# A change to a kernel

A Trainium2 kernel in raw Bass. Each change is traced through the code before it is run; then its result is given, and at the end why.

## The kernel

This version passes the check below. Parts that the changes do not touch are left out, as marked.

~~~python
from contextlib import ExitStack
import concourse.bass as bass
from concourse import mybir
ALU = mybir.AluOpType
ACT = mybir.ActivationFunctionType
AX = mybir.AxisListType
F32 = mybir.dt.float32
F32R = mybir.dt.float32r
F16 = mybir.dt.float16
BF16 = mybir.dt.bfloat16
P = 128
EPS = 1e-5
HEADS = 16
LAG = 3
DMA = 16
def at_least(eng, sem, value):
    if isinstance(value, int) and value <= 0:
        return
    eng.wait_ge(sem, value)
def xattn_ffn(nc, x, ctx, norm_g, norm_b, tnorm_g, tnorm_b, Wq, bq, Wk, bk, Wv, bv,
              U1, V1, b1, U2, V2, b2, out):
    B, T, D = x.shape
    N, L = ctx.shape[1], ctx.shape[2]
    HD = D // HEADS
    RANK, F = V1.shape
    assert D == 512 and RANK == P and HD == 32
    DC, LC, FC = D // P, L // P, F // P
    TB = 512
    TT = TB // P
    BLOCKS = B * T // TB
    PER_B = T // TB
    G = HEADS // 4
    J = 4
    KS = 3 * HD + 2
    VW = HD + 1
    HALF = HEADS // 2
    SCALE = float(HD) ** -0.5
    xf = x.rearrange("b t d -> (b t) d")
    of = out.rearrange("b t d -> (b t) d")
    with ExitStack() as stack:
        def sb(name, shape, dt=F32):
            return stack.enter_context(nc.sbuf_tensor(name, shape, dt))
        def psum(name):
            return stack.enter_context(nc.psum_tensor(name, [P, 512], F32))
        def sem(name):
            return stack.enter_context(nc.semaphore(name))
        wq = sb("wq", [P, 2, DC, D], F32R)
        u1 = sb("u1", [P, 2, DC, RANK], F32R)
        v1 = sb("v1", [P, 2, F], F32R)
        u2 = sb("u2", [P, 2, FC, RANK], F32R)
        v2 = sb("v2", [P, 2, D], F32R)
        bqs = sb("bqs", [P, DC])
        b1s = sb("b1s", [P, FC])
        q_bias = sb("q_bias", [P, DC])
# ... lines 55 to 69 stand in the diff
        kbd = sb("kbd", [P, G, J * N], F32R)
        vs = sb("vs", [N, HEADS, 3, VW], BF16)
# ... lines 72 to 81 stand in the diff
        pair = [psum(f"pair{i}") for i in range(2)]
        sc = [psum(f"sc{i}") for i in range(2)]
        dv = [psum(f"dv{i}") for i in range(4)]
        k_dram = nc.dram_tensor("k_dram", (2, P, G, B, N), F32, kind="Internal").ap()
        v_dram = nc.dram_tensor("v_dram", (B, N, HEADS * 3 * VW), BF16, kind="Internal").ap()
# ... lines 87 to 96 left out
        u1_raw = stage(DC, RANK, P)
        u2_raw = stage(FC, RANK, P)
        v1_raw = x1[:, :, :].rearrange("p t d -> p (t d)")
# ... lines 100 to 111 stand in the diff
        ks_in = sem("ks_in"); kbd_in = sem("kbd_in"); vs_in = sem("vs_in")
        q_in = sem("q_in"); m_in = sem("m_in")
        consts = sem("consts"); cleared = sem("cleared"); const_step = sem("const_step")
        setup_pe = sem("setup_pe"); setup_dve = sem("setup_dve"); setup_step = sem("setup_step")
# ... lines 116 to 133 stand in the diff
        Q_DMAS, K_DMAS, KBD_DMAS = 3 * J, 3 * J, J
        class Turn:
            def __init__(self, k, has_next=True, has_x=True):
                self.k, self.has_next, self.has_x = k, has_next, has_x
                if has_next:
                    p0 = PROLOGUE_PAIR + 14 * k
                    self.q, self.t2, self.pu1, self.pu2, self.t1 = p0, p0 + 4, p0 + 8, p0 + 9, p0 + 10
# ... lines 141 to 149 stand in the diff
        last = Turn(BLOCKS - 1, has_next=False, has_x=False)
        def run(eng, body):
            body(first)
# ... lines 153 to 156 left out
        T1_FIRST, Q_FIRST, T1_SECOND = 0, 4, 8
        block = stack.enter_context(nc.Block())
        @block.sync
        def _(sp):
            def tokens(ap, j):
                return ap[bass.ds(j * TB, TB), :].rearrange("(t p) d -> p t d", p=P)
# ... lines 163 to 173 left out
            def stack_q():
                for row, part in ((0, qh), (HD, ql), (2 * HD, qh)):
                    for j in range(J):
                        sp.dma_start(qs[row:row + HD, j].bitcast(F32),
                                     part[HD * j:HD * (j + 1)].bitcast(F32)).then_inc(q_in, DMA)
            def stack_max():
                for part in range(2):
# ... lines 181 to 187 stand in the diff
                sp.dma_start(dst, src).then_inc(vec_in, DMA)
            sp.dma_start(wq_raw, Wq.rearrange("(c p) n -> p c n", p=P)).then_inc(wq_in, DMA)
# ... lines 190 to 196 stand in the diff
            sp.dma_start(v1_raw, V1).then_inc(v1_in, DMA)
            for g in range(G):
# ... lines 199 to 246 stand in the diff
            def three(o, w, m, first_pass, last_pass, names=None):
                pe.matmul(o, w(0), m(0), start=first_pass, stop=False)
                pe.matmul(o, w(0), m(1), start=False, stop=False)
                return pe.matmul(o, w(1), m(0), start=False, stop=last_pass)
            def pair_bank(use, u):
                at_least(pe, pair_lo, use - 1)
                return pair[u % 2]
            def dv_bank(use, u):
# ... lines 255 to 261 stand in the diff
                    bank = pair_bank(use + c, c)
# ... lines 263 to 277 stand in the diff
                pe.matmul(bank[:, 0:J * N], qh[:, g, P * tt:P * (tt + 1)], kbd[:, g, :],
                          start=True, stop=True).then_inc(dv_full, 1)
            def turn_max(use, blk):
                pe.wait_ge(m_lo, blk + 1)
                at_least(pe, dv_free, use - 3)
# ... lines 283 to 297 stand in the diff
                for b in range(B):
                    mm = pe.transpose(dv[c][:, N * b:N * (b + 1)], c_nrm[:, b, P * c:P * (c + 1)], ident[0:N, 0:N])
                mm.then_inc(setup_pe, 1)
            pe.wait_ge(wq_in, DMA)
            pe.wait_ge(vec_in, DMA * 7)
            for g in range(G):
                for c in range(DC):
                    mm = pe.matmul(dv[3][:, g:g + 1], wq_raw[:, c, P * g:P * (g + 1)], nb[:, c:c + 1],
                                   start=(c == 0), stop=(c == DC - 1))
            mm.then_inc(setup_pe, 1)
            pe.wait_ge(wkv_in, DMA * 2)
            pe.wait_ge(setup_dve, LC)
            for g in range(G):
                for c in range(LC):
# ... lines 312 to 329 stand in the diff
            for s in range(TT * G):
                max_pass(0, s)
            pe.wait_ge(norm1, TT * 2)
            turn_x(T1_SECOND)
# ... lines 334 to 347 stand in the diff
                        bank = dv_bank(t.pv + u, u)
                        if t is not first and u == 0:
                            pe.wait_ge(vs_in, DMA * k)
                        for hh in range(HALF):
                            h = HALF * half + hh
                            if tt == 0:
                                pe.wait_ge(pl_odd if h % 2 else pl_even, HALF * k + h // 2 + 1)
                            o = bank[:, VW * hh:VW * (hh + 1)]
                            w = [pw[0:N, i, TB * h + P * tt:TB * h + P * (tt + 1)] for i in range(2)]
                            terms = [(0, 0), (0, 1), (0, 2), (1, 0), (1, 1)]
# ... lines 358 to 371 stand in the diff
                    pe.wait_ge(pair_hi, t.q + G)
                    pe.wait_ge(kbd_in, DMA * KBD_DMAS * (k + 2))
                for s in range(FC + LAG):
                    if s < FC:
                        bank = sc_bank(t.v1 + s, s)
                        three(bank[:], lambda i: v1[:, i, P * s:P * (s + 1)], lambda i: mid[:, i, :],
                              True, True).then_inc(sc_full, 1)
                        if t.has_next:
                            max_pass(t.sa, s)
                    if s >= LAG:
                        f = s - LAG
# ... lines 383 to 404 stand in the diff
                act.wait_ge(pair_full, use + 1)
                if bias is None:
                    act.activation(o, pair[u % 2][:], ACT.Copy).then_inc(pair_hi, 1)
                else:
                    act.activation(o, pair[u % 2][:], ACT.Identity, bias=bias).then_inc(pair_hi, 1)
# ... lines 410 to 417 left out
            act.wait_ge(setup_dve, LC + 1)
            for g in range(G):
                high(Q_FIRST + g, g, qh[:, g, :], q_bias[:, g:g + 1])
            for c in range(DC):
# ... lines 422 to 456 stand in the diff
                        high(t.t1 + c, c, xt[:, 0, c, :])
            run(act, body)
        @block.vector
        def _(dve):
            def low(use, u, o, hi, bias=None):
                dve.wait_ge(pair_hi, use + 1)
                if bias is None:
                    dve.tensor_tensor(o, pair[u % 2][:], hi.bitcast(F32), ALU.subtract).then_inc(pair_lo, 1)
                else:
                    dve.scalar_tensor_tensor(out=o, in0=pair[u % 2][:], scalar=bias, in1=hi.bitcast(F32),
                                             op0=ALU.add, op1=ALU.subtract).then_inc(pair_lo, 1)
            def stats(src, st, mv, part, done, n):
                for tt in range(TT):
                    ins = dve.bn_stats(st[:, tt, :], src[:, tt, :])
                ins.then_inc(part, 1)
                dve.wait_ge(part, n + 1)
                dve.nop().then_inc(dve_waited, 1)
                for tt in range(TT):
                    ins = dve.bn_aggr(mv[:, tt, :], st[:, tt, :])
                ins.then_inc(done, 1)
# ... lines 477 to 482 left out
            def split_max(blk, use):
                dve.wait_ge(dv_free, use)
                hi, lo = msp[:, :, 0:HEADS], msp[:, :, HEADS:2 * HEADS]
                dve.tensor_copy(hi.bitcast(F32R), mneg).then_inc(m_hi, 1)
                dve.wait_ge(m_hi, blk + 1)
                dve.tensor_tensor(lo.bitcast(F32R), mneg, hi, ALU.subtract).then_inc(m_lo, 1)
# ... lines 489 to 499 stand in the diff
            ins.then_inc(ctx_stats, 1)
            dve.wait_ge(ctx_stats, 1)
            for b in range(B):
                ins = dve.bn_aggr(mv2[0:N, b, :], st2[0:N, b, :])
            ins.then_inc(ctx_stats, 1)
            dve.wait_ge(ctx_coef, 2)
            for b in range(B):
                ins = dve.tensor_scalar(c_nrm[:, b, :], c_raw[:, b, :], mv2[0:N, b, 0:1], ln2[0:N, 1, b:b + 1],
# ... lines 508 to 517 left out
            for c in range(DC):
                ins = dve.tensor_scalar(wq[:, 0, c, :], wq_raw[:, c, :], ng[:, c:c + 1], None, ALU.mult)
            ins.then_inc(wq_hi, 1)
            dve.wait_ge(wq_hi, 1)
            for c in range(DC):
                ins = dve.scalar_tensor_tensor(out=wq[:, 1, c, :], in0=wq_raw[:, c, :], scalar=ng[:, c:c + 1],
                                               in1=wq[:, 0, c, :].bitcast(F32), op0=ALU.mult, op1=ALU.subtract)
# ... lines 525 to 548 stand in the diff
                    part = vs[:, :, i, 0:HD]
                    dve.tensor_copy(part, vf).then_inc(m_red, 1)
                    step += 1
                    dve.wait_ge(m_red, step)
                    if i < 2:
                        dve.tensor_tensor(vf, vf, part, ALU.subtract).then_inc(m_red, 1)
# ... lines 555 to 567 stand in the diff
            for c in range(DC):
# ... lines 569 to 622 stand in the diff
                if t.has_next:
                    save_max(k + 1, t.mt)
# ... lines 625 to 635 stand in the diff
                mean, var = mv1[:, :, 0], mv1[:, :, 1]
                s = LN1_STEPS * n
                pool.nop().then_inc(pool_waited, 1)
                pool.tensor_scalar(ln1[:, 0, :], var, EPS, 1.0, ALU.add, ALU.mult).then_inc(ln1_step, 1)
                pool.wait_ge(ln1_step, s + 1)
                pool.tensor_tensor(ln1[:, 1, :], ln1[:, 0, :], mhalf[:], ALU.pow).then_inc(ln1_step, 1)
                pool.wait_ge(ln1_step, s + 2)
                pool.tensor_tensor(ln1[:, 2, :], var, ln1[:, 1, :], ALU.mult).then_inc(ln1_step, 1)
                pool.wait_ge(ln1_step, s + 3)
                pool.tensor_tensor(ln1[:, 3, :], ln1[:, 2, :], ln1[:, 1, :], ALU.mult).then_inc(ln1_step, 1)
                pool.wait_ge(ln1_step, s + 4)
                pool.nop().then_inc(pool_waited, 1)
                pool.tensor_scalar(ln1[:, 0, :], ln1[:, 3, :], EPS, 1.0, ALU.add, ALU.mult).then_inc(ln1_step, 1)
                pool.wait_ge(ln1_step, s + 5)
                pool.tensor_tensor(ln1[:, 2, :], ln1[:, 0, :], mhalf[:], ALU.pow).then_inc(ln1_step, 1)
                pool.wait_ge(ln1_step, s + 6)
                pool.tensor_tensor(ln1[:, 4, :], ln1[:, 1, :], ln1[:, 2, :], ALU.mult).then_inc(ln1_step, 1)
                pool.wait_ge(ln1_step, s + 7)
                pool.tensor_tensor(ln1[:, 3, :], mean, ln1[:, 4, :], ALU.mult).then_inc(ln1_step, 1)
                pool.wait_ge(ln1_step, s + 8)
                pool.nop().then_inc(pool_waited, 1)
                pool.tensor_scalar(ln1[:, 5, :], ln1[:, 3, :], -1.0, 0.0, ALU.mult, ALU.add).then_inc(ln1_step, 1)
# ... lines 658 to 664 stand in the diff
            pool.wait_ge(const_step, 1)
            pool.affine_select(out=ident[:], in_=ident[:], compare_op=ALU.not_equal, fill=1.0, base=0,
# ... lines 667 to 681 left out
            for n, (w, w_raw) in enumerate(((u1, u1_raw), (v2, v2_raw[:, 0, :]), (u2, u2_raw), (v1, v1_raw))):
                pool.wait_ge(w_hi, n + 1)
                pool.tensor_tensor(w[:, 1], w_raw, w[:, 0].bitcast(F32), ALU.subtract).then_inc(w_lo, 1)
                if n == 1:
                    pool.wait_ge(st1_done, 2)
                    coefficients1(1)
                    pool.wait_ge(pair_full, T1_FIRST + DC)
                    for tt in range(TT):
                        normalise(tt)
# ... lines 691 to 705 stand in the diff
                pool.wait_ge(ln2_step, s + 2)
                pool.tensor_tensor(ln2[:, 2, :], mv2[:, :, 0], ln2[:, 1, :], ALU.mult).then_inc(ln2_step, 1)
# ... lines 708 to 728 stand in the diff
        'L0_ffn_U1', 'L0_ffn_V1', 'L0_ffn_b1', 'L0_ffn_U2', 'L0_ffn_V2', 'L0_ffn_b2']
_CHUNKED = {'L0_xattn_norm_g', 'L0_xattn_norm_b', 'L0_xattn_tnorm_g', 'L0_xattn_tnorm_b', 'L0_xattn_bq',
# ... lines 731 to 750 left out
~~~

## The check

Each version is built for the chip and then run in the instruction-level simulator with its race detector on. The run must end, and the outputs must be finite and agree with the reference within bounds. A version can fail by a data race, a semaphore race, a deadlock, NaN or inf, wrong values, a read of memory that it has not written, or a refusal by the build. The simulator fills memory that was never written with NaN and refuses most reads of bytes that still belong to an earlier tile.

## Change 1, to the kernel above

~~~diff
--- before.py
+++ after.py
@@ -55,15 +55,15 @@
         b2_all = sb("b2_all", [P, D])
         ident = sb("ident", [P, P])
         mhalf = sb("mhalf", [P, TT])
-        xa = sb("xa", [P, TT, D])
         x1 = sb("x1", [P, TT, D])
         xn = sb("xn", [P, TT, D])
         ytmp = sb("ytmp", [P, 2, D])
         xt = sb("xt", [P, 2, DC, TB], F32R)
+        x1t = sb("x1t", [P, 2, DC, TB], F32R)
         qh = sb("qh", [P, G, TB], F32R)
         ql = sb("ql", [P, G, TB])
-        qs = sb("qs", [KS, J, G, TB], F32R)
-        pt = sb("pt", [P, 4, TB])
+        qs = sb("qs", [P, J, G, TB], F32R)
+        pt = xn[0:N]
         pw = sb("pw", [P, 2, HEADS * TB], F16)
         mid = sb("mid", [P, 2, TB], F32R)
         ks = sb("ks", [KS, J, G, N], F32R)
@@ -72,10 +72,10 @@
         st1 = sb("st1", [P, TT, 6])
         mv1 = sb("mv1", [P, TT, 2])
         ln1 = sb("ln1", [P, 6, TT])
-        st2 = ytmp[:, 0, 0:TT * 6].rearrange("p (t s) -> p t s", t=TT)
+        st2 = sb("st2", [P, TT, 6])
         mv2 = sb("mv2", [P, TT, 2])
         ln2 = sb("ln2", [P, 4, TT])
-        rinv = sb("rinv", [P, 2, 2, HALF])
+        rinv = sb("rinv", [P, 2, HALF])
         mneg = ytmp[:, 1, 0:TT * HEADS].rearrange("p (t h) -> p t h", t=TT)
         msp = ytmp[:, 1, TT * HEADS:3 * TT * HEADS].rearrange("p (t h) -> p t h", t=TT)
         mrow = ytmp[0:2 * HEADS, 0, :]
@@ -100,12 +100,13 @@
         qflat = ql[:, :, :].rearrange("p g t -> p (g t)")
         c_raw = qflat[0:N, 0:B * L].rearrange("p (b l) -> p b l", b=B)
         c_nrm = qflat[0:N, B * L:2 * B * L].rearrange("p (b l) -> p b l", b=B)
-        c_t = qflat[:, 2 * B * L:2 * B * L + LC * B * N].rearrange("p (c n) -> p c n", c=LC)
-        kf = pt[:, 0, 0:B * N]
-        k_hl = pt[:, 1, 0:2 * B * N].rearrange("p (i n) -> p i n", i=2)
-        bv_all = pt[0:N, 2, :]
-        ng, nb, tg, tb, bks = (pt[:, 3, 4 * i:4 * i + n] for i, n in enumerate((DC, DC, LC, LC, DC)))
-        xa_in = sem("xa_in"); x1_in = sem("x1_in"); out_done = sem("out_done")
+        c_t = ytmp[:, 1, 0:LC * B * N].rearrange("p (c n) -> p c n", c=LC)
+        vecs = 2 * B * L
+        ng, nb, tg, tb, bks = (qflat[:, vecs + 4 * i:vecs + 4 * i + n] for i, n in enumerate((DC, DC, LC, LC, DC)))
+        kf = ytmp[:, 0, 0:B * N]
+        k_hl = [qs[:, g, 0:2, 0:B * N] for g in range(G)]
+        bv_all = b2_all[0:N, :]
+        x_in = sem("x_in"); x1_in = sem("x1_in"); out_done = sem("out_done")
         ctx_in = sem("ctx_in"); vec_in = sem("vec_in"); row_in = sem("row_in")
         wq_in = sem("wq_in"); wkv_in = sem("wkv_in"); v1_in = sem("v1_in"); ffn_in = sem("ffn_in")
         k_saved = sem("k_saved"); v_saved = sem("v_saved")
@@ -116,18 +117,18 @@
         ctx_stats = sem("ctx_stats"); ctx_coef = sem("ctx_coef")
         w_hi = sem("w_hi"); w_lo = sem("w_lo"); wq_hi = sem("wq_hi"); wq_lo = sem("wq_lo")
         pair_full = sem("pair_full"); pair_hi = sem("pair_hi"); pair_lo = sem("pair_lo")
-        sc_full = sem("sc_full"); sc_free = sem("sc_free")
+        sc_full = sem("sc_full"); sc_done = sem("sc_done")
         dv_full = sem("dv_full"); dv_free = sem("dv_free")
-        exp_done = sem("exp_done"); ph_done = sem("ph_done")
+        ph_odd = sem("ph_odd")
         pl_even = sem("pl_even"); pl_odd = sem("pl_odd")
         st1_part = sem("st1_part"); st1_done = sem("st1_done"); ln1_step = sem("ln1_step")
         norm1 = sem("norm1")
         rinv_done = sem("rinv_done"); x1_sum = sem("x1_sum")
         st2_part = sem("st2_part"); st2_done = sem("st2_done"); ln2_step = sem("ln2_step")
         norm2 = sem("norm2"); x1_b2 = sem("x1_b2")
-        gelu_done = sem("gelu_done"); h_hi = sem("h_hi"); h_even = sem("h_even"); h_odd = sem("h_odd")
+        h_hi = sem("h_hi"); h_even = sem("h_even"); h_odd = sem("h_odd")
         u2_done = sem("u2_done")
-        m_red = sem("m_red"); m_hi = sem("m_hi"); m_lo = sem("m_lo"); m_row = sem("m_row")
+        m_red = sem("m_red"); m_hi = sem("m_hi"); m_lo = sem("m_lo")
         dve_waited = sem("dve_waited"); pool_waited = sem("pool_waited")
         LN1_STEPS, LN2_STEPS = 9, 4
         PROLOGUE_PAIR, PROLOGUE_DV = 3 * 4, TT * G + TT
@@ -141,9 +142,10 @@
                 else:
                     p0 = PROLOGUE_PAIR + 14 * k - 4
                     self.q, self.t2, self.pu1, self.pu2, self.t1 = None, p0, p0 + 4, p0 + 5, None
-                d0 = PROLOGUE_DV + 32 * k
-                self.pv, self.sa, self.mt = d0, d0 + 8, d0 + 24
-                self.v2 = d0 + 28 if has_next else d0 + 8
+                self.pu2_before = PROLOGUE_PAIR + 14 * (k - 1) + 9
+                d0 = PROLOGUE_DV - TT + 32 * k
+                self.v2, self.pv, self.sa, self.mt = d0, d0 + 4, d0 + 12, d0 + 28
+                self.v2_last = d0 + 12
                 self.sb, self.v1 = 32 * k, 32 * k + 16
         first = Turn(0)
         last_x = Turn(BLOCKS - 2, has_x=False)
@@ -181,7 +183,7 @@
                     sp.dma_start(qs[3 * HD + part:3 * HD + part + 1].bitcast(F32)
                                  .rearrange("p j g t -> p (j g) t"),
                                  mrow[HEADS * part:HEADS * (part + 1), :]).then_inc(m_in, DMA)
-            sp.dma_start(xa[:], tokens(xf, 0)).then_inc(xa_in, DMA)
+            sp.dma_start(xn[:], tokens(xf, 0)).then_inc(x_in, DMA)
             sp.dma_start(c_raw, ctx.rearrange("b n l -> n b l")).then_inc(ctx_in, DMA)
             for dst, src in ((ng, norm_g), (nb, norm_b), (tg, tnorm_g), (tb, tnorm_b), (bqs[:], bq),
                              (bks, bk), (b1s[:], b1)):
@@ -190,7 +192,6 @@
             sp.dma_start(wk_raw, Wk.rearrange("(c p) n -> p c n", p=P)).then_inc(wkv_in, DMA)
             sp.dma_start(wv_raw, Wv.rearrange("(c p) n -> p c n", p=P)).then_inc(wkv_in, DMA)
             sp.dma_start(bv_all, bv.rearrange("(a d) -> a d", a=1).to_broadcast([N, D])).then_inc(row_in, DMA)
-            sp.dma_start(b2_all[:], b2.rearrange("(a d) -> a d", a=1).to_broadcast([P, D])).then_inc(row_in, DMA)
             sp.dma_start(u1_raw, U1.rearrange("(c p) n -> p c n", p=P)).then_inc(ffn_in, DMA)
             sp.dma_start(v2_raw[:, 0, :], V2).then_inc(ffn_in, DMA)
             sp.dma_start(u2_raw, U2.rearrange("(c p) n -> p c n", p=P)).then_inc(ffn_in, DMA)
@@ -199,48 +200,54 @@
                 sp.wait_ge(setup_dve, LC + 1 + g + 1)
                 for part in range(2):
                     sp.dma_start(k_dram[part, :, g].rearrange("p b n -> p (b n)"),
-                                 k_hl[:, part, :]).then_inc(k_saved, DMA)
-            for n, b in enumerate(reversed(range(B))):
-                sp.wait_ge(setup_dve, LC + 1 + G + n + 1)
-                sp.dma_start(v_dram[b], vs[:].rearrange("n h i w -> n (h i w)")).then_inc(v_saved, DMA)
+                                 k_hl[g][:, part, :].bitcast(F32)).then_inc(k_saved, DMA)
+            sp.wait_ge(pair_full, T1_FIRST + DC)
+            sp.dma_start(xn[:], tokens(xf, 1)).then_inc(x_in, DMA)
             sp.wait_ge(k_saved, DMA * 2 * G)
             sp.wait_ge(cleared, 2)
             load_diagonal(0)
             load_keys(0)
-            sp.wait_ge(norm1, TT)
-            sp.dma_start(xa[:], tokens(xf, 1)).then_inc(xa_in, DMA)
             sp.wait_ge(pair_lo, Q_FIRST + G)
             stack_q()
-            sp.wait_ge(m_row, 1)
+            for n, b in enumerate(reversed(range(B))):
+                sp.wait_ge(setup_dve, LC + 1 + G + n + 1)
+                sp.dma_start(v_dram[b], vs[:].rearrange("n h i w -> n (h i w)")).then_inc(v_saved, DMA)
+            sp.dma_start(b2_all[:], b2.rearrange("(a d) -> a d", a=1).to_broadcast([P, D])).then_inc(row_in, DMA)
+            sp.wait_ge(dv_free, PROLOGUE_DV)
             stack_max()
             def body(t):
                 k = t.k
-                if t is first:
-                    sp.wait_ge(w_lo, 4)
-                at_least(sp, out_done, DMA * k)
-                sp.dma_start(x1[:], tokens(xf, k)).then_inc(x1_in, DMA)
                 if t is not first:
-                    sp.wait_ge(dv_full, t.pv)
+                    sp.wait_ge(dv_full, t.v2)
                     sp.dma_start(vs[:].rearrange("n h i w -> n (h i w)"),
                                  v_dram[bass.ds(k // PER_B, 1)].rearrange("b n f -> (b n) f")
                                  ).then_inc(vs_in, DMA)
                 else:
                     sp.wait_ge(v_saved, DMA * B)
-                if t.has_x:
-                    sp.wait_ge(norm1, TT * (k + 2))
-                    sp.dma_start(xa[:], tokens(xf, k + 2)).then_inc(xa_in, DMA)
-                if t.has_next:
-                    sp.wait_ge(dv_full, t.pv)
+                if t.has_next:
+                    sp.wait_ge(dv_full, t.v2)
                     load_diagonal((k + 1) // PER_B)
+                if t is first:
+                    sp.wait_ge(w_lo, 4)
+                else:
+                    sp.wait_ge(dv_free, t.v2 + TT)
+                    sp.dma_start(tokens(of, k - 1), x1[:]).then_inc(out_done, DMA)
+                    sp.wait_ge(out_done, DMA * k)
+                sp.dma_start(x1[:], tokens(xf, k)).then_inc(x1_in, DMA)
+                if t.has_next:
                     sp.wait_ge(sc_full, t.sb + HEADS)
                     load_keys((k + 1) // PER_B)
                     sp.wait_ge(pair_lo, t.q + G)
                     stack_q()
-                    sp.wait_ge(m_row, k + 2)
+                if t.has_x:
+                    sp.wait_ge(pair_full, t.t2 + DC)
+                    sp.dma_start(xn[:], tokens(xf, k + 2)).then_inc(x_in, DMA)
+                if t.has_next:
+                    sp.wait_ge(dv_free, t.mt + TT)
                     stack_max()
-                sp.wait_ge(dv_free, t.v2 + TT)
-                sp.dma_start(tokens(of, k), x1[:]).then_inc(out_done, DMA)
             run(sp, body)
+            sp.wait_ge(dv_free, last.v2_last + TT)
+            sp.dma_start(tokens(of, BLOCKS - 1), x1[:]).then_inc(out_done, DMA)
             sp.wait_ge(out_done, DMA * BLOCKS)
         @block.tensor
         def _(pe):
@@ -255,7 +262,7 @@
                 at_least(pe, dv_free, use - 3)
                 return dv[u % 4]
             def sc_bank(use, u):
-                at_least(pe, sc_free, use - 1)
+                at_least(pe, sc_done, use - 1)
                 return sc[u % 2]
             def turn_x(use):
                 for c in range(DC):
@@ -263,15 +270,15 @@
                     for tt in range(TT):
                         mm = pe.transpose(bank[:, P * tt:P * (tt + 1)], xn[:, tt, P * c:P * (c + 1)], ident[:])
                     mm.then_inc(pair_full, 1)
-            def project_q(use, g, between=None):
-                bank = pair_bank(use + g, g)
-                for c in range(DC):
-                    mm = three(bank[:], lambda i: wq[:, i, c, P * g:P * (g + 1)],
-                               lambda i: xt[:, i, c, :], c == 0, c == DC - 1)
-                    if c == DC - 1:
-                        mm.then_inc(pair_full, 1)
-                    if between:
-                        between(c)
+            def project_q(use, g, c, x_use):
+                if c == 0:
+                    pair_bank(use + g, g)
+                if g == 0:
+                    pe.wait_ge(pair_lo, x_use + c + 1)
+                mm = three(pair[g % 2][:], lambda i: wq[:, i, c, P * g:P * (g + 1)],
+                           lambda i: xt[:, i, c, :], c == 0, c == DC - 1)
+                if c == DC - 1:
+                    mm.then_inc(pair_full, 1)
             def max_pass(use, s):
                 tt, g = divmod(s, G)
                 bank = dv_bank(use + s, s)
@@ -283,15 +290,19 @@
                 for tt in range(TT):
                     mm = pe.transpose(dv[0][0:2 * HEADS, P * tt:P * (tt + 1)], msp[:, tt, :], ident[:])
                 mm.then_inc(dv_full, TT)
-            def scores(t, g, j):
-                h = J * g + j
+            def scores(t, h):
+                g, j = divmod(h, J)
                 bank = sc_bank(t.sb + h, h)
                 if h == 0:
                     pe.wait_ge(q_in, DMA * Q_DMAS * (t.k + 1))
                     pe.wait_ge(m_in, DMA * 2 * (t.k + 1))
                     pe.wait_ge(ks_in, DMA * K_DMAS * (t.k + 1))
-                pe.matmul(bank[0:N, :], ks[:, j, g, :], qs[:, j, g, :],
+                pe.matmul(bank[0:N, :], ks[:, j, g, :], qs[0:KS, j, g, :],
                           start=True, stop=True).then_inc(sc_full, 1)
+            def output_rows(use, tt):
+                bank = dv_bank(use + tt, tt)
+                three(bank[:], lambda i: mid[:, i, P * tt:P * (tt + 1)], lambda i: v2[:, i, :],
+                      True, True).then_inc(dv_full, 1)
             pe.wait_ge(consts, 1)
             pe.wait_ge(setup_step, 1)
             for c in range(LC):
@@ -312,18 +323,18 @@
                     mm = pe.matmul((pair + sc)[g][:, 0:B * N], wk_raw[:, c, P * g:P * (g + 1)], c_t[:, c, :],
                                    start=(c == 0), stop=(c == LC - 1))
                 mm.then_inc(setup_pe, 1)
+            pe.wait_ge(norm1, TT)
+            pe.wait_ge(setup_dve, LC + 1 + 2)
+            turn_x(T1_FIRST)
+            pe.wait_ge(wq_lo, 1)
+            for g in range(G):
+                for c in range(DC):
+                    project_q(Q_FIRST, g, c, T1_FIRST)
             for n, b in enumerate(reversed(range(B))):
                 for c in range(LC):
                     mm = pe.matmul(dv[n][0:N, :], c_t[:, c, N * b:N * (b + 1)], wv_raw[:, c, :],
                                    start=(c == 0), stop=(c == LC - 1))
                 mm.then_inc(setup_pe, 1)
-            pe.wait_ge(norm1, TT)
-            pe.wait_ge(setup_dve, LC + 1 + 2)
-            turn_x(T1_FIRST)
-            pe.wait_ge(pair_lo, T1_FIRST + DC)
-            pe.wait_ge(wq_lo, 1)
-            for g in range(G):
-                project_q(Q_FIRST, g)
             pe.wait_ge(pair_hi, Q_FIRST + G)
             pe.wait_ge(kbd_in, DMA * KBD_DMAS)
             pe.wait_ge(setup_dve, LC + 1 + G + B)
@@ -334,14 +345,17 @@
             turn_max(TT * G, 0)
             def body(t):
                 k = t.k
-                if t.has_next:
-                    pe.wait_ge(pair_lo, t.q)
-                    for g in range(G):
-                        project_q(t.q, g, lambda j: scores(t, g, j))
-                else:
-                    for g in range(G):
-                        for j in range(J):
-                            scores(t, g, j)
+                if t is not first:
+                    pe.wait_ge(pair_lo, t.pu2_before + 1)
+                    output_rows(t.v2, 0)
+                    output_rows(t.v2, 1)
+                for h in range(HEADS):
+                    scores(t, h)
+                    if h < 2:
+                        if t is not first:
+                            output_rows(t.v2, 2 + h)
+                    elif h < 2 + (G - 1) * DC and t.has_next:
+                        project_q(t.q, (h - 2) // DC, (h - 2) % DC, t.q - DC)
                 for tt in range(TT):
                     for half in range(2):
                         u = 2 * tt + half
@@ -358,14 +372,17 @@
                             for n, (i, v) in enumerate(terms):
                                 mm = pe.matmul(o, w[i], vs[:, h, v, :], start=(n == 0), stop=(n == len(terms) - 1))
                         mm.then_inc(dv_full, 1)
+                if t.has_next:
+                    for c in range(DC):
+                        project_q(t.q, G - 1, c, t.q - DC)
                 pe.wait_ge(norm2, TT * (k + 1))
                 turn_x(t.t2)
-                pe.wait_ge(pair_lo, t.t2 + DC)
                 if t is first:
                     pe.wait_ge(w_lo, 4)
                 bank = pair_bank(t.pu1, 0)
                 for c in range(DC):
-                    mm = three(bank[:], lambda i: u1[:, i, c, :], lambda i: xt[:, i, c, :], c == 0, c == DC - 1)
+                    pe.wait_ge(pair_lo, t.t2 + c + 1)
+                    mm = three(bank[:], lambda i: u1[:, i, c, :], lambda i: x1t[:, i, c, :], c == 0, c == DC - 1)
                 mm.then_inc(pair_full, 1)
                 pe.wait_ge(pair_lo, t.pu1 + 1)
                 if t.has_next:
@@ -383,22 +400,18 @@
                         if f == 0:
                             acc = pair_bank(t.pu2, 1)
                         pe.wait_ge(h_odd if f % 2 else h_even, FC // 2 * k + f // 2 + 1)
-                        mm = three(acc[:], lambda i: u2[:, i, f, :], lambda i: xt[:, i, f % 4, :],
+                        mm = three(acc[:], lambda i: u2[:, i, f, :], lambda i: x1t[:, i, f % 4, :],
                                    f == 0, f == FC - 1)
-                        mm.then_inc(u2_done, 1)
-                pe.wait_ge(u2_done, FC * (k + 1))
-                pe.nop().then_inc(pair_full, 1)
+                        mm.then_inc(u2_done if f < FC - 1 else pair_full, 1)
                 if t.has_next:
                     turn_max(t.mt, k + 1)
                 if t.has_x:
                     pe.wait_ge(norm1, TT * (k + 3))
                     turn_x(t.t1)
-                pe.wait_ge(pair_lo, t.pu2 + 1)
-                for tt in range(TT):
-                    bank = dv_bank(t.v2 + tt, tt)
-                    three(bank[:], lambda i: mid[:, i, P * tt:P * (tt + 1)], lambda i: v2[:, i, :],
-                          True, True).then_inc(dv_full, 1)
             run(pe, body)
+            pe.wait_ge(pair_lo, last.pu2 + 1)
+            for tt in range(TT):
+                output_rows(last.v2_last, tt)
         @block.scalar
         def _(act):
             def high(use, u, o, bias=None):
@@ -422,35 +435,39 @@
                 high(T1_SECOND + c, c, xt[:, 0, c, :])
             def body(t):
                 k = t.k
-                for g in range(G):
-                    for j in range(J):
-                        h = J * g + j
-                        act.wait_ge(sc_full, t.sb + h + 1)
-                        at_least(act, pl_odd if h % 2 else pl_even, HALF * k + (h - 4) // 2 + 1)
-                        act.activation(pt[0:N, h % 4, :], sc[h % 2][0:N, :], ACT.Exp).then_inc(exp_done, 1)
-                        act.wait_ge(exp_done, HEADS * k + h + 1)
-                        act.nop().then_inc(sc_free, 1)
-                    if t.has_next:
+                for h in range(HEADS):
+                    act.wait_ge(sc_full, t.sb + h + 1)
+                    at_least(act, pl_odd if h % 2 else pl_even, HALF * k + (h - 4) // 2 + 1)
+                    ins = act.activation(pt[:, h % 4, :], sc[h % 2][0:N, :], ACT.Exp)
+                    if h % 2 == 0:
+                        ins = act.activation(pw[0:N, 0, TB * h:TB * (h + 1)], sc[0][0:N, :], ACT.Exp)
+                    ins.then_inc(sc_done, 1)
+                    if t.has_next and h > 2 and (h - 2) % DC == DC - 1:
+                        g = (h - 2) // DC
                         if g == 0:
                             act.wait_ge(q_in, DMA * Q_DMAS * (k + 1))
                         high(t.q + g, g, qh[:, g, :], q_bias[:, g:g + 1])
+                if t.has_next:
+                    high(t.q + G - 1, G - 1, qh[:, G - 1, :], q_bias[:, G - 1:G])
                 act.wait_ge(ln2_step, LN2_STEPS * (k + 1))
                 for tt in range(TT):
                     act.activation(xn[:, tt, :], x1[:, tt, :], ACT.Identity, bias=ln2[:, 3, tt:tt + 1],
                                    scale=ln2[:, 1, tt:tt + 1]).then_inc(norm2, 1)
                 for c in range(DC):
-                    high(t.t2 + c, c, xt[:, 0, c, :])
+                    high(t.t2 + c, c, x1t[:, 0, c, :])
                 high(t.pu1, 0, mid[:, 0, :])
                 if t.has_next:
                     act.wait_ge(q_in, DMA * Q_DMAS * (k + 2))
                 for f in range(FC):
                     act.wait_ge(sc_full, t.v1 + f + 1)
                     if f >= 4:
-                        act.wait_ge(h_odd if f % 2 else h_even, FC // 2 * k + (f - 4) // 2 + 1)
-                    act.activation(ql[:, f % 4, :], sc[f % 2][:], ACT.Gelu_apprx_tanh,
-                                   bias=b1s[:, f:f + 1]).then_inc(gelu_done, 1)
-                    act.wait_ge(gelu_done, FC * k + f + 1)
-                    act.nop().then_inc(sc_free, 1)
+                        act.wait_ge(u2_done, (FC - 1) * k + f - 3)
+                    ins = act.activation(ql[:, f % 4, :], sc[f % 2][:], ACT.Gelu_apprx_tanh,
+                                         bias=b1s[:, f:f + 1])
+                    if f % 2 == 0:
+                        ins = act.activation(x1t[:, 0, f % 4, :], sc[0][:], ACT.Gelu_apprx_tanh,
+                                             bias=b1s[:, f:f + 1])
+                    ins.then_inc(sc_done, 1)
                 high(t.pu2, 1, mid[:, 0, :])
                 if t.has_x:
                     for c in range(DC):
@@ -489,11 +506,9 @@
             def save_max(blk, use):
                 at_least(dve, m_in, DMA * 2 * blk)
                 dve.wait_ge(dv_full, use + TT)
-                dve.tensor_copy(mrow, dv[0][0:2 * HEADS, :]).then_inc(m_row, 1)
-                dve.wait_ge(m_row, blk + 1)
-                dve.nop().then_inc(dv_free, TT)
-            dve.wait_ge(xa_in, DMA)
-            stats(xa, st1, mv1, st1_part, st1_done, 0)
+                dve.tensor_copy(mrow, dv[0][0:2 * HEADS, :]).then_inc(dv_free, TT)
+            dve.wait_ge(x_in, DMA)
+            stats(xn, st1, mv1, st1_part, st1_done, 0)
             dve.wait_ge(ctx_in, DMA)
             for b in range(B):
                 ins = dve.bn_stats(st2[0:N, b, :], c_raw[:, b, :])
@@ -525,24 +540,26 @@
             ins.then_inc(wq_lo, 1)
             for g in range(G):
                 dve.wait_ge(setup_pe, LC + 1 + g + 1)
-                if g:
-                    dve.wait_ge(k_saved, DMA * 2 * g)
+                dve.wait_ge(setup_dve, LC + 1 + g)
                 dve.tensor_scalar(kf, (pair + sc)[g][:, 0:B * N], bks[:, g:g + 1], SCALE,
                                   ALU.add, ALU.mult).then_inc(m_red, 1)
                 dve.wait_ge(m_red, 2 * g + 1)
-                dve.tensor_copy(k_hl[:, 0, :].bitcast(F32R), kf).then_inc(m_red, 1)
+                dve.tensor_copy(k_hl[g][:, 0, :], kf).then_inc(m_red, 1)
                 dve.wait_ge(m_red, 2 * g + 2)
-                dve.tensor_tensor(k_hl[:, 1, :].bitcast(F32R), kf, k_hl[:, 0, :],
-                                  ALU.subtract).then_inc(setup_dve, 1)
-            dve.wait_ge(row_in, DMA * 2)
+                dve.tensor_tensor(k_hl[g][:, 1, :], kf, k_hl[g][:, 0, :].bitcast(F32), ALU.subtract).then_inc(setup_dve, 1)
+            for c in range(DC):
+                low(T1_FIRST + c, c, xt[:, 1, c, :], xt[:, 0, c, :])
+            for g in range(G):
+                low(Q_FIRST + g, g, ql[:, g, :].bitcast(F32R), qh[:, g, :], q_bias[:, g:g + 1])
+            dve.wait_ge(row_in, DMA)
             dve.wait_ge(cleared, 3)
             step = 2 * G
             for n, b in enumerate(reversed(range(B))):
-                vf = ytmp[0:N, 1, :].rearrange("n (h d) -> n h d", h=HEADS)
+                vf = ytmp[0:N, 0, :].rearrange("n (h d) -> n h d", h=HEADS)
                 if n:
                     dve.wait_ge(v_saved, DMA * n)
                 dve.wait_ge(setup_pe, LC + 1 + G + n + 1)
-                dve.tensor_tensor(ytmp[0:N, 1, :], dv[n][0:N, :], bv_all, ALU.add).then_inc(m_red, 1)
+                dve.tensor_tensor(ytmp[0:N, 0, :], dv[n][0:N, :], bv_all, ALU.add).then_inc(m_red, 1)
                 step += 1
                 dve.wait_ge(m_red, step)
                 for i in range(3):
@@ -555,13 +572,9 @@
                         step += 1
                         dve.wait_ge(m_red, step)
                 dve.nop().then_inc(setup_dve, 1)
-            for c in range(DC):
-                low(T1_FIRST + c, c, xt[:, 1, c, :], xt[:, 0, c, :])
-            for g in range(G):
-                low(Q_FIRST + g, g, ql[:, g, :].bitcast(F32R), qh[:, g, :], q_bias[:, g:g + 1])
-            dve.wait_ge(xa_in, DMA * 2)
+            dve.wait_ge(x_in, DMA * 2)
             dve.wait_ge(norm1, TT)
-            stats(xa, st1, mv1, st1_part, st1_done, 1)
+            stats(xn, st1, mv1, st1_part, st1_done, 1)
             for s in range(TT * G):
                 reduce_max(0, s)
             split_max(0, TT * G)
@@ -569,54 +582,81 @@
                 low(T1_SECOND + c, c, xt[:, 1, c, :], xt[:, 0, c, :])
             save_max(0, TT * G)
             dve.wait_ge(w_lo, 4)
+            def output_rows(blk, use, tt):
+                if tt == 0:
+                    dve.wait_ge(x1_b2, TT * (blk + 1))
+                dve.wait_ge(dv_full, use + tt + 1)
+                dve.tensor_tensor(x1[:, tt, :], dv[tt][:], x1[:, tt, :], ALU.add).then_inc(dv_free, 1)
             def body(t):
                 k = t.k
-                for g in range(G):
-                    for j in range(J):
-                        h = J * g + j
-                        dve.wait_ge(exp_done, HEADS * k + h + 1)
+                if t is not first:
+                    output_rows(k - 1, t.v2, 0)
+                    output_rows(k - 1, t.v2, 1)
+                for h in range(HEADS):
+                    if h < 2 and t is not first:
+                        output_rows(k - 1, t.v2, 2 + h)
+                    if h % 2:
+                        dve.wait_ge(sc_done, t.sb + h + 1)
                         hi, lo = (pw[0:N, i, TB * h:TB * (h + 1)] for i in range(2))
-                        dve.tensor_copy(hi, pt[0:N, h % 4, :]).then_inc(ph_done, 1)
-                        if h % 2:
-                            dve.wait_ge(ph_done, HEADS * k + h + 1)
-                            dve.tensor_tensor(lo, pt[0:N, h % 4, :], hi, ALU.subtract).then_inc(pl_odd, 1)
-                    if t.has_next:
+                        dve.tensor_copy(hi, pt[:, h % 4, :]).then_inc(ph_odd, 1)
+                        dve.wait_ge(ph_odd, HALF * k + h // 2 + 1)
+                        dve.tensor_tensor(lo, pt[:, h % 4, :], hi, ALU.subtract).then_inc(pl_odd, 1)
+                    if t.has_next and h > 2 and (h - 2) % DC == DC - 1:
+                        g = (h - 2) // DC
                         low(t.q + g, g, ql[:, g, :].bitcast(F32R), qh[:, g, :], q_bias[:, g:g + 1])
-                    if t.has_x and g == G - 2:
-                        dve.wait_ge(xa_in, DMA * (k + 3))
-                        dve.wait_ge(norm1, TT * (k + 2))
-                        stats(xa, st1, mv1, st1_part, st1_done, k + 2)
                 dve.wait_ge(x1_in, DMA * (k + 1))
                 for tt in range(TT):
                     for half in range(2):
                         u = 2 * tt + half
                         bank = dv[u % 4][:, 0:HALF * VW].rearrange("p (h w) -> p h w", w=VW)
                         dve.wait_ge(dv_full, t.pv + u + 1)
-                        dve.reciprocal(rinv[:, tt % 2, half, :], bank[:, :, HD]).then_inc(rinv_done, 1)
+                        dve.reciprocal(rinv[:, half, :], bank[:, :, HD]).then_inc(rinv_done, 1)
                         dve.wait_ge(rinv_done, 2 * TT * k + u + 1)
                         dve.tensor_tensor(
                             ytmp[:, tt % 2, 256 * half:256 * (half + 1)].rearrange("p (h d) -> p h d", d=HD),
                             bank[:, :, 0:HD],
-                            rinv[:, tt % 2, half, :].unsqueeze(2).to_broadcast([P, HALF, HD]),
+                            rinv[:, half, :].unsqueeze(2).to_broadcast([P, HALF, HD]),
                             ALU.mult).then_inc(dv_free, 1)
                     dve.wait_ge(dv_free, t.pv + 2 * tt + 2)
                     dve.tensor_tensor(x1[:, tt, :], x1[:, tt, :], ytmp[:, tt % 2, :], ALU.add).then_inc(x1_sum, 1)
-                dve.wait_ge(x1_sum, TT * (k + 1))
-                stats(x1, st2, mv2, st2_part, st2_done, k)
+                    dve.wait_ge(x1_sum, TT * k + tt + 1)
+                    ins = dve.bn_stats(st2[:, tt, :], x1[:, tt, :])
+                ins.then_inc(st2_part, 1)
+                dve.wait_ge(st2_part, k + 1)
+                dve.nop().then_inc(dve_waited, 1)
+                for tt in range(TT):
+                    ins = dve.bn_aggr(mv2[:, tt, :], st2[:, tt, :])
+                ins.then_inc(st2_done, 1)
+                if t.has_next:
+                    low(t.q + G - 1, G - 1, ql[:, G - 1, :].bitcast(F32R), qh[:, G - 1, :], q_bias[:, G - 1:G])
                 for c in range(DC):
-                    low(t.t2 + c, c, xt[:, 1, c, :], xt[:, 0, c, :])
+                    low(t.t2 + c, c, x1t[:, 1, c, :], x1t[:, 0, c, :])
                 low(t.pu1, 0, mid[:, 1, :], mid[:, 0, :])
                 for f in range(FC):
-                    dve.wait_ge(gelu_done, FC * k + f + 1)
-                    if f >= 4:
-                        dve.wait_ge(u2_done, FC * k + f - 3)
-                    dve.tensor_copy(xt[:, 0, f % 4, :], ql[:, f % 4, :]).then_inc(h_hi, 1)
+                    if f % 2:
+                        dve.wait_ge(sc_done, t.v1 + f + 1)
+                        if f >= 4:
+                            dve.wait_ge(u2_done, (FC - 1) * k + f - 3)
+                        dve.tensor_copy(x1t[:, 0, f % 4, :], ql[:, f % 4, :]).then_inc(h_hi, 1)
                     if t.has_next:
                         reduce_max(t.sa, f)
-                    if f % 2 == 0:
-                        dve.wait_ge(h_hi, FC * k + f + 1)
-                        dve.tensor_tensor(xt[:, 1, f % 4, :], ql[:, f % 4, :], xt[:, 0, f % 4, :].bitcast(F32),
-                                          ALU.subtract).then_inc(h_even, 1)
+                    if f % 2:
+                        dve.wait_ge(h_hi, FC // 2 * k + f // 2 + 1)
+                        dve.tensor_tensor(x1t[:, 1, f % 4, :], ql[:, f % 4, :], x1t[:, 0, f % 4, :].bitcast(F32),
+                                          ALU.subtract).then_inc(h_odd, 1)
+                    if t.has_x:
+                        if f == 4:
+                            dve.wait_ge(x_in, DMA * (k + 3))
+                        if 4 <= f < 4 + TT:
+                            ins = dve.bn_stats(st1[:, f - 4, :], xn[:, f - 4, :])
+                        if f == 4 + TT - 1:
+                            ins.then_inc(st1_part, 1)
+                        if f == 4 + TT:
+                            dve.wait_ge(st1_part, k + 3)
+                            dve.nop().then_inc(dve_waited, 1)
+                            for tt in range(TT):
+                                ins = dve.bn_aggr(mv1[:, tt, :], st1[:, tt, :])
+                            ins.then_inc(st1_done, 1)
                 if t.has_next:
                     split_max(k + 1, t.sa + TT * G)
                 low(t.pu2, 1, mid[:, 1, :], mid[:, 0, :])
@@ -625,11 +665,9 @@
                 if t.has_x:
                     for c in range(DC):
                         low(t.t1 + c, c, xt[:, 1, c, :], xt[:, 0, c, :])
-                dve.wait_ge(x1_b2, TT * (k + 1))
-                for tt in range(TT):
-                    dve.wait_ge(dv_full, t.v2 + tt + 1)
-                    dve.tensor_tensor(x1[:, tt, :], dv[tt % 4][:], x1[:, tt, :], ALU.add).then_inc(dv_free, 1)
             run(dve, body)
+            for tt in range(TT):
+                output_rows(BLOCKS - 1, last.v2_last, tt)
         @block.gpsimd
         def _(pool):
             def coefficients1(n):
@@ -658,7 +696,7 @@
                 pool.wait_ge(ln1_step, s + 9)
             def normalise(tt):
                 pool.nop().then_inc(pool_waited, 1)
-                pool.tensor_scalar(xn[:, tt, :], xa[:, tt, :], ln1[:, 4, tt:tt + 1], ln1[:, 5, tt:tt + 1],
+                pool.tensor_scalar(xn[:, tt, :], xn[:, tt, :], ln1[:, 4, tt:tt + 1], ln1[:, 5, tt:tt + 1],
                                    ALU.mult, ALU.add).then_inc(norm1, 1)
             pool.memset(mhalf[:], -0.5)
             pool.memset(ident[:], 0.0).then_inc(const_step, 1)
@@ -691,15 +729,12 @@
             def body(t):
                 k = t.k
                 for h in range(0, HEADS, 2):
-                    pool.wait_ge(ph_done, HEADS * k + h + 1)
+                    pool.wait_ge(sc_done, t.sb + h + 1)
                     hi, lo = (pw[0:N, i, TB * h:TB * (h + 1)] for i in range(2))
-                    pool.tensor_tensor(lo, pt[0:N, h % 4, :], hi, ALU.subtract).then_inc(pl_even, 1)
-                if t.has_x:
-                    pool.wait_ge(st1_done, k + 3)
-                    coefficients1(k + 2)
+                    pool.tensor_tensor(lo, pt[:, h % 4, :], hi, ALU.subtract).then_inc(pl_even, 1)
                 pool.wait_ge(st2_done, k + 1)
+                pool.nop().then_inc(pool_waited, 1)
                 s = LN2_STEPS * k
-                pool.nop().then_inc(pool_waited, 1)
                 pool.tensor_scalar(ln2[:, 0, :], mv2[:, :, 1], EPS, 1.0, ALU.add, ALU.mult).then_inc(ln2_step, 1)
                 pool.wait_ge(ln2_step, s + 1)
                 pool.tensor_tensor(ln2[:, 1, :], ln2[:, 0, :], mhalf[:], ALU.pow).then_inc(ln2_step, 1)
@@ -708,21 +743,22 @@
                 pool.wait_ge(ln2_step, s + 3)
                 pool.nop().then_inc(pool_waited, 1)
                 pool.tensor_scalar(ln2[:, 3, :], ln2[:, 2, :], -1.0, 0.0, ALU.mult, ALU.add).then_inc(ln2_step, 1)
-                pool.wait_ge(norm2, TT * (k + 1))
-                chores = [("b2", tt) for tt in range(TT)] + ([("ln", tt) for tt in range(TT)] if t.has_x else [])
                 for n in range(FC // 2):
-                    f = 2 * n + 1
-                    pool.wait_ge(h_hi, FC * k + f + 1)
-                    pool.tensor_tensor(xt[:, 1, f % 4, :], ql[:, f % 4, :], xt[:, 0, f % 4, :].bitcast(F32),
-                                       ALU.subtract).then_inc(h_odd, 1)
-                    if n < len(chores):
-                        what, tt = chores[n]
-                        if what == "b2":
-                            pool.tensor_tensor(x1[:, tt, :], x1[:, tt, :], b2_all[:], ALU.add).then_inc(x1_b2, 1)
-                        else:
-                            if tt == 0:
-                                pool.wait_ge(pair_full, t.t2 + DC)
-                            normalise(tt)
+                    f = 2 * n
+                    pool.wait_ge(sc_done, t.v1 + f + 1)
+                    pool.tensor_tensor(x1t[:, 1, f % 4, :], ql[:, f % 4, :], x1t[:, 0, f % 4, :].bitcast(F32),
+                                       ALU.subtract).then_inc(h_even, 1)
+                    if n < TT:
+                        if n == 0:
+                            pool.wait_ge(norm2, TT * (k + 1))
+                            if t is first:
+                                pool.wait_ge(row_in, DMA * 2)
+                        pool.tensor_tensor(x1[:, n, :], x1[:, n, :], b2_all[:], ALU.add).then_inc(x1_b2, 1)
+                    elif t.has_x:
+                        if n == TT:
+                            pool.wait_ge(st1_done, k + 3)
+                            coefficients1(k + 2)
+                        normalise(n - TT)
             run(pool, body)
 _INS = ['x', 'ctx_768', 'L0_xattn_norm_g', 'L0_xattn_norm_b', 'L0_xattn_tnorm_g', 'L0_xattn_tnorm_b',
         'L0_xattn_Wq', 'L0_xattn_bq', 'L0_xattn_Wk', 'L0_xattn_bk', 'L0_xattn_Wv', 'L0_xattn_bv',
~~~

### Trace

1. The hunks in order.
 - SBUF: `xa` goes, `pt` becomes `xn[0:N]`, `x1t` is new, `qs` has P rows, `st2` is its own tensor, `rinv` halves.
 - Setup aliases: `c_t` in ytmp slot 1, `kf` in slot 0, the vectors in `qflat`, `k_hl` in `qs`, `bv_all` in `b2_all`.
 - Semaphores: `sc_free`, `exp_done`, `gelu_done`, `ph_done`, `m_row` go; `sc_done`, `ph_odd` come.
 - Turn: new dv numbering, with output rows of k-1 moved into turn k.
 - SP: new order of loads and stores.
 - PE: projections interleaved by chunk, V setup moved later.
 - ACT: even `pw` and even `x1t` highs written directly.
 - DVE: odd splits only, LN1 stats inside the FFN loop.
 - Pool: even lows, in-place normalise.

2. Space. `xa` and `pt` free 8192 + 8192 bytes and `x1t` takes 2*4*512*4 = 16384. `st2` adds 96, `rinv` returns 64: net +32. The 16 max passes inside the FC loop give FC = 16. Sum: wq, v1, u2, xt, x1t 81920; u1, v2, ytmp, mid 16384; x1, xn, qh, ql 32768; qs and pw 65536; b2_all, ident, mhalf and biases 2672; vs 3168; small tiles about 480; ks and kbd 128N. Total is 202928 + 128N against about 208 KiB. N = 64 gives 211120 and N = 77 gives 212784. N is not printed, but the old kernel sat only 32 bytes lower. This closes for those sizes.

3. dv numbering. `d0 = 16 + 32k`. Turn 0: v2 = 16 (the slot of the prologue's `turn_max`), pv = 20, sa = 28, mt = 44. Turn 1: v2 = 48 = 44 + 4. The last turn has pv = d0+4 and v2_last = d0+12. Every base is a multiple of 4, so `dv[u % 4]` matches `use - 3`. `save_max` adds TT on the copy itself, so 16 + 4 = 20 = PROLOGUE_DV, which SP awaits before `stack_max`.

4. Pair numbering. Turn 0: q = 12, x_use = 8 = T1_SECOND. Turn 1: q = 26, previous t1 = 22 = q-4. `pu2_before` for k = 1 is 21 = turn 0's pu2. Last: t2 = 12+14k-4, one past last_x's pu2. Bank parities agree.

5. Does the interleaving deadlock? PE finishes g 0, 1, 2 at h = 5, 9, 13; ACT and DVE drain them at the same h. g = 3 follows PV on PE, and ACT takes it after the exps, DVE after the LN2 statistics. PE's next `turn_x(t.t2)` first needs pair_lo t2-1, i.e. g 0 to 2. No cycle appears.

6. Can `pt` over `xn` collide? Exp h = 0 of turn k+1 waits sc_full, which PE raises after `turn_x(t.t1)` has read xn. The LN2 result is written after `ln2_step`, which follows Pool's even lows and, through `st2_done`, DVE's odd lows. The reload waits `pair_full, t.t2 + DC`. Statistics wait x_in 16(k+3); turn 0 needs 48, the third load. `normalise` waits st1_done. Each owner is ordered.

7. Does the single `sc_done` cover both even activations? Exp into `pt` goes first and exp into `pw` carries the increment; the Trainium skill says ScalarE is strict FIFO. Pool waits `t.sb + h + 1` before reading both. PE reuses the bank at use-1, counted after both reads.

8. Even `pw` in the first turn: ACT has no printed w_lo wait, and `pw` is wide enough to be the staging area for raw weights. Could Pool still read `u2_raw`? Lines 87 to 96, with `stage`, are left out. If `stage` fills `pw` in source order, wq (8 KiB), wk and wv come ahead of u1 and u2. The `qflat` bound 2*B*L <= 2048 and the `dv[c]` use suggest L = 256, so wk and wv take 4 KiB each and 16 KiB in all. ACT writes only `pw[0:N, 0]`, the first 16 KiB; u2 would lie in the second. wq, wk and wv have PE and DVE readers that are finished before scores. Pool writes the second half after its own subtractions; DVE waits `w_lo, 4`. No fault is shown, though the layout is unseen.

9. FFN ring. `u2_done` receives 15 per turn; f = 4 waits 15k+1, f = 15 waits 15k+12, each meaning matmul f-4. The f = 15 matmul raises pair_full instead, so pu2 has exactly one increment. ACT's first write to x1t at f = 0 follows sc_full, which PE issues after `pair_lo, t.pu1 + 1`, so U1's reads are finished. Pool's even lows inherit ACT's u2_done wait via sc_done. `h_hi` counts 8 per turn and the wait is 8k+f//2+1, right for f = 1 and f = 15.

10. Could LN1 inside the ring stall? DVE reads tt 0..3 at f = 4..7 and raises st1_done at f = 8. Pool waits at n = 4 after the h_even for f = 8. DVE at f = 8 needs only PE's max pass 8, and its f = 7 needs u2 of f = 3. SP's load comes after `stack_q`, whose `pair_lo, t.q + G` precedes t2. It closes without a cycle.

11. Output in the next turn. SP waits `dv_free, t.v2 + TT`, stores x1, waits out_done 16k, then reloads x1. DVE waits `x1_in` before adding. Pool's bias add waits norm2, so ACT has read x1, and DVE's output row waits x1_b2. `mid` is rewritten only after t2, behind PE's output matmuls. The final store brings out_done to 16*BLOCKS.

12. Setup aliases. `k_hl` is saved before `stack_q` (k_saved 2G). The vectors at qflat 1024 onwards lie in ql[:, 2]; their printed users, wq scaling, the nb matmul and bks, precede the first ql low. `c_t` is read by V before DVE's max loop writes mneg. `vf` reuses `kf`'s slot on DVE: an earlier read, later write, with eight lows between, covered because DVE's `setup_pe` wait before `vf` follows PE's `pair_lo` waits in `project_q`, which cover DVE's T1 lows and so the earlier read of `kf`. b2 is loaded only after setup_dve counts every V block; DVE's `row_in` 16 can be only bv, Pool awaits 32.

13. vs and kbd. `dv_full >= t.v2` is 48 in turn 1, past PV and max passes of turn 0. In turn 0 it is 16, all prologue max passes. mrow is rewritten after m_in; scores' m_in wait precedes PV, so ytmp slot 0 is safe. `rinv` reuse at u+2 is behind `dv_free, t.pv + 2*tt + 2`.

14. Nothing printed breaks. The riskiest new access is ACT's even write to `pw` in the first turn; the slice `pw[0:N, 0, ...]` keeps it off the later staged weights if they are laid out in source order. Next comes `pt` on `xn`, closed by `pair_full, t.t2 + DC`. The forecast is a pass, with the hidden staging as the residual doubt.

Verdict before the run: it passes the check (chance of passing: 77 in 100).

### Result

The version passed the check.

## Why change 1 passed

A near version failed with a data race:

~~~text
RaceCondition: Single-core race (core 0)
WRITE(ql) without proper synchronization with prior op READ(ql) which is PE instruction #99, but this WRITE is only synchronized with PE instructions through #98.
Prior Instruction I-458 :  PE Matmult out=[dt.float32@dv0_set:[[512, 77], [1, 512]]] in=[dt.float32@pw_set+3584:[[8192, 128], [1, 512]], dt.float32@ql_set+1613:[[2048, 128], [1, 77]]] start_tensor_calc=True stop_tensor_calc=False tile_size=(128, 128) tile_position=(0, 0) 
[cut]
~~~

From that version to this one (the hunks that bear on the fault; 2 others are left out):

~~~diff
--- before.py
+++ after.py
@@ -101,6 +101,6 @@
         c_raw = qflat[0:N, 0:B * L].rearrange("p (b l) -> p b l", b=B)
         c_nrm = qflat[0:N, B * L:2 * B * L].rearrange("p (b l) -> p b l", b=B)
-        c_t = qflat[:, 2 * B * L:2 * B * L + LC * B * N].rearrange("p (c n) -> p c n", c=LC)
-        vecs = 2 * B * L + LC * B * N
+        c_t = ytmp[:, 1, 0:LC * B * N].rearrange("p (c n) -> p c n", c=LC)
+        vecs = 2 * B * L
         ng, nb, tg, tb, bks = (qflat[:, vecs + 4 * i:vecs + 4 * i + n] for i, n in enumerate((DC, DC, LC, LC, DC)))
         kf = ytmp[:, 0, 0:B * N]
@@ -556,9 +556,9 @@
             step = 2 * G
             for n, b in enumerate(reversed(range(B))):
-                vf = ytmp[0:N, 1, :].rearrange("n (h d) -> n h d", h=HEADS)
+                vf = ytmp[0:N, 0, :].rearrange("n (h d) -> n h d", h=HEADS)
                 if n:
                     dve.wait_ge(v_saved, DMA * n)
                 dve.wait_ge(setup_pe, LC + 1 + G + n + 1)
-                dve.tensor_tensor(ytmp[0:N, 1, :], dv[n][0:N, :], bv_all, ALU.add).then_inc(m_red, 1)
+                dve.tensor_tensor(ytmp[0:N, 0, :], dv[n][0:N, :], bv_all, ALU.add).then_inc(m_red, 1)
                 step += 1
                 dve.wait_ge(m_red, step)
~~~

The weak place is `c_t`. The change moves the V matmuls on PE behind the four `project_q` groups, and DVE writes `low(Q_FIRST + g, g, ql[:, g, :]...)` before its V work. So `c_t` is still wanted while `ql` is being filled.

The near version kept `c_t` in `qflat`. Its message gives the PE read as `ql_set+1613`, 77 wide, into `dv0`, moving `pw_set+3584`. That fits N = 77, B = 2, L = 384: 4 * 384 + 77 = 1613, the first V matmul for b = 1. All of `c_t` (1536 to 1997) lay in `ql[:, 3]`. The writer is not named; likely it is DVE's low for g = 3, whose `pair_hi` wait reaches only the last Q projection, likely PE #98, while the read is #99.

Here `c_t = ytmp[:, 1, 0:LC * B * N]`, 462 of 512 elements. The next writer of that slot is `mneg` in DVE's max loop, behind `dve.wait_ge(setup_pe, LC + 1 + G + n + 1)` for both batches. `vf` moves to `ytmp[0:N, 0, :]`, because in slot 1 it would overwrite `c_t` while the second batch's V matmuls may read it (not run).

The original kernel kept `c_t` in `ql` safely, with V before Q on PE and DVE. The rule, from the message and code: with no barrier between, the writer's wait must cover the last reader on each other engine.

On a chip. No chip run of this version is shown, and a pass in the simulator leaves that open.

The trace in hindsight. The forecast was right, but step 12 settled `c_t` only against `mneg`; it never set it against the `ql` lows or said why `vf` left slot 1.

Step 8 is false in "suggest L = 256" (384), and in "wk and wv take 4 KiB each and 16 KiB in all": they take 6 KiB each, 20 KiB with wq's 8, so wv (14 to 20 KiB) crosses the 16 KiB line. The step's closing still holds, since PE's V reads precede scores. It rested on the left-out `stage` lines. Step 12 is false in "The vectors at qflat 1024 onwards lie in ql[:, 2]": they start at 1536, in `ql[:, 3]`.

With N = 77, step 2's sum is 212784 bytes; the pass settles that doubt.

To carry over. When a change moves a group of matmuls later on PE, find which buffer each operand aliases and check that every later writer's wait reaches the last moved matmul, including writers on DVE that were formerly behind it.
